# Group norm, deformable convolution, attention, gated feed-forward and a recurrent layer

A Trainium2 kernel in raw Bass, and a series of changes to it. Each change is traced through the code, then its result is given.

The kernel normalises the input and samples it with a deformable convolution. It then runs eight token blocks of attention and gated feed-forward, whose results feed a recurrent cell of 256 steps. Each engine has its own instruction stream, and counted semaphores such as `at_mm`, `s_max`, `gates` and `h_done` order reads and writes across streams. One loop, `for g in EVERY`, interleaves the cell step `g` with the stages of later token blocks, which start `LEAD + 2` steps ahead. The eight PSUM banks are first shared by the convolution and projection stages. In the step loop they become `b_ig`, `b_o`, `b_fill` and the attention banks, and `fill` adds zero matmuls into `b_fill` to keep TensorE busy.

## The inputs

The reference program's inputs, by name, type and shape:

~~~text
x: float32 [4, 16, 16, 64]
L0_conv_offset_w: float32 [3, 3, 64, 27]
L0_conv_offset_b: float32 [1, 1, 1, 27]
L0_conv_dcn_weight: float32 [64, 64, 3, 3]
L1_attn_w_qkv: float32 [768, 64]
L1_attn_w_out: float32 [64, 256]
L1_attn_b_out: float32 [64]
L1_attn_w1: float32 [256, 64]
L1_attn_wv: float32 [256, 64]
L1_attn_w2: float32 [64, 256]
L1_attn_ln1_g: float32 [64]
L1_attn_ln1_b: float32 [64]
L1_attn_ln2_g: float32 [64]
L1_attn_ln2_b: float32 [64]
L1_ffn_U_i: float32 [64, 64]
L1_ffn_V_i: float32 [64, 64]
L1_ffn_b_i: float32 [64]
L1_ffn_U_f: float32 [64, 64]
L1_ffn_V_f: float32 [64, 64]
L1_ffn_b_f: float32 [64]
L1_ffn_U_c: float32 [64, 64]
L1_ffn_V_c: float32 [64, 64]
L1_ffn_b_c: float32 [64]
L1_ffn_U_o: float32 [64, 64]
L1_ffn_V_o: float32 [64, 64]
L1_ffn_b_o: float32 [64]
~~~

## The kernel

This version passes the check below.

~~~python
from contextlib import ExitStack
import numpy as np
import concourse.bass as bass
from concourse import mybir
F32 = mybir.dt.float32
BF16 = mybir.dt.bfloat16
ALU = mybir.AluOpType
ACT = mybir.ActivationFunctionType
AX = mybir.AxisListType
P = 128
B, SIDE, C = 4, 16, 64
N = SIDE * SIDE
TAPS = 9
OFFS = 3 * TAPS
HALVES = N // P
HEADS, HD = 8, 32
HG = HEADS * HD // P
HPG = HEADS // HG
DFF = 256
FT = DFF // P
TT = 32
NT = N // TT
STEPS = TT
HC = C // 2
CHUNK = 16
LEAD = 38
OUT_LAG = 2
GN_EPS = LN_EPS = 1e-5
STEP_COLS = 1800
K_ID, K_PAIR, K_MASK, K_BASE, K_GRID = 0, 128, 256, 260, 296
K_END = 312
CW_OW, CW_DW = 0, TAPS * 2 * OFFS
CW_OB = CW_DW + TAPS * C
CW_END = CW_OB + 1
AW_QKV, AW_OUT, AW_W1, AW_WV = 0, 768, 768 + HG * C, 768 + HG * C + DFF
AW_W2 = AW_WV + DFF
AW_BO = AW_W2 + FT * C
AW_END = AW_BO + 1
LW_V, LW_U, LW_END = 0, 3 * C, 6 * C
VEC_BO, VEC_G1, VEC_B1, VEC_G2, VEC_B2 = range(5)
def hybrid_kernel(nc, x_fm2, x_fm, conv_w, attn_w, lstm_w, vecs, consts, out):
    ctx = ExitStack()
    with ctx:
        def sb(name, shape, dt=F32):
            return ctx.enter_context(nc.sbuf_tensor(name, shape, dt))
        def bank(name):
            return ctx.enter_context(nc.psum_tensor(name, [P, 512], F32))
        def sem(name):
            return ctx.enter_context(nc.semaphore(name))
        X2 = sb("X2", [P, 2, N])
        X = sb("X", [C, B, N])
        CW = sb("CW", [P, CW_END])
        AW = sb("AW", [P, AW_END])
        LW = sb("LW", [C + 1, LW_END])
        VEC = sb("VEC", [P, 5, C])
        K = sb("K", [P, K_END])
        ident = K[:, K_ID:K_ID + P]
        pair = K[:, K_PAIR:K_PAIR + P]
        head_mask = K[:, K_MASK:K_MASK + HPG]
        base = K[:, K_BASE:K_BASE + 36].rearrange("p (h k d) -> p h k d", h=2, d=2)
        grid = K[:, K_GRID:K_GRID + SIDE]
        OW = CW[:, CW_OW:CW_DW].rearrange("p (t o) -> p t o", t=TAPS)
        DW = CW[:, CW_DW:CW_OB]
        OB = CW[0:2 * OFFS, CW_OB:CW_OB + 1]
        gstat = sb("gstat", [P, 2, 6])
        gmv = sb("gmv", [P, 2, 2])
        gsq = sb("gsq", [P, 2, 1])
        gme = sb("gme", [P, 2, 2])
        gvar = sb("gvar", [P, 2, 1])
        grs = sb("grs", [P, 2, 1])
        XN = sb("XN", [P, 2, SIDE + 2, SIDE + 2])
        XC = sb("XC", [P, 2, N])
        OM = sb("OM", [2 * OFFS, 2, N])
        POS = sb("POS", [P, 2, B, TAPS, HALVES])
        MK = sb("MK", [P, B, TAPS, HALVES])
        HAT = sb("HAT", [P, 2, B, TAPS, HALVES, SIDE])
        A = sb("A", [P, 4, HALVES, N])
        AT = sb("AT", [P, 4, 2, HALVES, P])
        Z = sb("Z", [P, 2, B, TAPS, C])
        T0F = sb("T0F", [C, NT, B, TT])
        T0 = sb("T0", [P, NT, C])
        st0 = sb("st0", [P, NT, 6])
        mv0 = sb("mv0", [P, NT, 2])
        rs0 = sb("rs0", [P, NT, 1])
        Y = sb("Y", [P, NT, C])
        YB = sb("YB", [P, NT, C])
        TB = sb("TB", [P, NT, C])
        YF = sb("YF", [C, B, N])
        KF = sb("KF", [P, HG, B, N])
        V = sb("V", [P, B, HALVES, HEADS * HD])
        QB = sb("QB", [P, HG, B, HPG, TT])
        nmax = sb("nmax", [P, 2])
        rsum = sb("rsum", [P, 2])
        rinv = sb("rinv", [P, 2])
        E = sb("E", [P, 2, N])
        ET = sb("ET", [P, 2, HALVES, P])
        O = sb("O", [P, HG, B, TT])
        AY = sb("AY", [C, P])
        R1 = sb("R1", [P, C])
        R2 = sb("R2", [P, C])
        X1 = sb("X1", [P, C])
        GE = sb("GE", [P, FT, P])
        FF = sb("FF", [P, FT, P])
        st = sb("st", [P, 3, 6])
        mv = sb("mv", [P, 3, 2])
        rs = sb("rs", [P, 3, 1])
        half_neg = sb("half_neg", [P, NT])
        T1 = sb("T1", [P, NT, C])
        LN3 = sb("LN3", [P, C])
        XT = sb("XT", [C + 1, NT, B, TT])
        VW = sb("VW", [P, 3, C])
        UW = sb("UW", [C + 1, 3, C])
        H = sb("H", [P, STEPS, B])
        HF = sb("HF", [C, B, TT])
        SA = sb("SA", [C, 2, B, 4])
        CS = sb("CS", [C, B, 4])
        TO = sb("TO", [C, B])
        OUT = sb("OUT", [P, 2, C])
        FB = sb("FB", [P, 512], BF16)
        banks = [bank(f"bank{i}") for i in range(8)]
        b_misc, b_om, b_omt = banks[0], banks[1], banks[2]
        b_z = banks[3:7]
        b_at = banks[1:4]
        b_cv = banks[4:6]
        b_ig, b_o, b_fill, b_s0, b_s1, b_et, b_pv, b_t = banks
        b_s = [b_s0, b_s1]
        b_w = [b_pv, b_t]
        TC = b_o[0:C, 256:256 + B]
        ld_x, ld_x1, ld_cw, ld_aw, ld_lw, ld_k, ld_v, zeroed = (sem(n) for n in (
            "ld_x", "ld_x1", "ld_cw", "ld_aw", "ld_lw", "ld_k", "ld_v", "zeroed"))
        v_link = sem("v_link")
        p_link = sem("p_link")
        gn_sent, gn_avg, gn_var, gn_rs, xn_done, xc_done = (sem(n) for n in (
            "gn_sent", "gn_avg", "gn_var", "gn_rs", "xn_done", "xc_done"))
        om_mm, om_sb, omt_done, mask_act, mask_done, dist, hat_abs, hat_act, hat_done = (sem(n) for n in (
            "om_mm", "om_sb", "omt_done", "mask_act", "mask_done", "dist", "hat_abs", "hat_act", "hat_done"))
        z_mm, z_sb, a_done, at_mm, at_sb, cv_mm, t0f_done = (sem(n) for n in (
            "z_mm", "z_sb", "a_done", "at_mm", "at_sb", "cv_mm", "t0f_done"))
        t0_mm, t0_sb, ln0_mv, ln0_rs, y_done, yt_mm, yf_done, kv_mm, kv_sb, yb_done = (sem(n) for n in (
            "t0_mm", "t0_sb", "ln0_mv", "ln0_rs", "y_done", "yt_mm", "yf_done", "kv_mm", "kv_sb", "yb_done"))
        q_mm, q_done, s_mm, s_max, e_done, e_inv, e_norm, et_mm, et_sb, pv_mm, o_done = (sem(n) for n in (
            "q_mm", "q_done", "s_mm", "s_max", "e_done", "e_inv", "e_norm", "et_mm", "et_sb", "pv_mm", "o_done"))
        y_mm, r_done, ay_done, h_mm, ge_done, ff_done, ff_mm, t_mv, t_rs, t1_done, ln3_done, xt_mm, xt_done = (
            sem(n) for n in ("y_mm", "r_done", "ay_done", "h_mm", "ge_done", "ff_done", "ff_mm", "t_mv",
                             "t_rs", "t1_done", "ln3_done", "xt_mm", "xt_done"))
        t_link = sem("t_link")
        st_done = sem("st_done")
        tp_link = sem("tp_link")
        lw_done, ig_mm, o_mm, gates, o_gate, u_done, cell, tanh_c, h_done = (sem(n) for n in (
            "lw_done", "ig_mm", "o_mm", "gates", "o_gate", "u_done", "cell", "tanh_c", "h_done"))
        hf_done, out_mm, out_add, stored = (sem(n) for n in ("hf_done", "out_mm", "out_add", "stored"))
        block = ctx.enter_context(nc.Block())
        GROUPS = [(b, k) for b in range(B) for k in range(TAPS)]
        UNITS = [(hg, b) for hg in range(HG) for b in range(B)]
        NU = len(UNITS)
        LAST = NT * STEPS
        def start(m):
            return m * STEPS - LEAD
        def at(g):
            return [(m, g - start(m)) for m in range(NT) if -2 <= g - start(m) < LEAD]
        def leaving(g):
            m, o = divmod(g - OUT_LAG, STEPS)
            return m - 1 if o == 0 and 1 <= m <= NT else None
        EVERY = range(start(0) - 2, LAST + 8)
        @block.sync
        def _(sp):
            sp.dma_start(X2[:], x_fm2).then_inc(ld_x, 16)
            sp.dma_start(CW[:], conv_w).then_inc(ld_cw, 16)
            sp.dma_start(AW[:], attn_w).then_inc(ld_aw, 16)
            sp.dma_start(VEC[:], vecs.rearrange("(o v) c -> o v c", o=1).to_broadcast([P, 5, C])).then_inc(ld_v, 16)
            for m in range(NT):
                sp.wait_ge(out_add, m + 1)
                if m >= 1:
                    sp.wait_ge(stored, 16 * B * m)
                for b in range(B):
                    sp.dma_start(out[b, m * TT:(m + 1) * TT, :], OUT[TT * b:TT * (b + 1), m % 2, :]).then_inc(stored, 16)
            sp.wait_ge(stored, NT * 16 * B)
        @block.gpsimd
        def _(pool):
            def link(ins, n=[0]):
                n[0] += 1
                ins.then_inc(p_link, 1)
                pool.wait_ge(p_link, n[0])
            nc.gpsimd.memset(XN[:], 0.0).then_inc(zeroed, 1)
            nc.gpsimd.memset(half_neg[:], -0.5).then_inc(zeroed, 1)
            nc.gpsimd.memset(H[:], 0.0).then_inc(zeroed, 1)
            nc.gpsimd.memset(VW[:], 0.0).then_inc(zeroed, 1)
            nc.gpsimd.memset(XT[:], 1.0).then_inc(zeroed, 1)
            nc.gpsimd.memset(SA[:], 1.0).then_inc(zeroed, 1)
            nc.gpsimd.memset(CS[:], 0.0).then_inc(zeroed, 1)
            nc.gpsimd.memset(FB[:], 0.0).then_inc(zeroed, 1)
            nc.gpsimd.memset(QB[:], 0.0).then_inc(zeroed, 1)
            pool.wait_ge(zeroed, 9)
            nc.gpsimd.memset(SA[:, :, :, 0], 0.0).then_inc(zeroed, 1)
            pool.wait_ge(gn_var, 1)
            link(nc.gpsimd.tensor_scalar(gvar[:], gvar[:], GN_EPS, None, ALU.add))
            nc.gpsimd.tensor_tensor(grs[:, :, 0], gvar[:, :, 0], half_neg[:, 0:2], ALU.pow).then_inc(gn_rs, 1)
            pool.wait_ge(ld_lw, 16)
            for g, s in ((0, 0.5), (1, 1.0), (2, 0.5)):
                nc.gpsimd.tensor_scalar(VW[0:C, g, :], LW[0:C, LW_V + C * g:LW_V + C * (g + 1)], 0.5 * s, None,
                                        ALU.mult).then_inc(lw_done, 1)
                nc.gpsimd.tensor_scalar(UW[:, g, :], LW[:, LW_U + C * g:LW_U + C * (g + 1)], s, None,
                                        ALU.mult).then_inc(lw_done, 1)
            pool.wait_ge(ln0_mv, NT)
            link(nc.gpsimd.tensor_scalar(rs0[:, :, 0], mv0[:, :, 1], LN_EPS, None, ALU.add))
            nc.gpsimd.tensor_tensor(rs0[:, :, 0], rs0[:, :, 0], half_neg[:], ALU.pow).then_inc(ln0_rs, 1)
            pool.wait_ge(ld_v, 16)
            pool.wait_ge(t0_sb, 1)
            nc.gpsimd.tensor_tensor(TB[:], T0[:], VEC[:, VEC_B2:VEC_B2 + 1, :].to_broadcast([P, NT, C]),
                                    ALU.add).then_inc(yb_done, 1)
            pool.wait_ge(y_done, NT)
            nc.gpsimd.tensor_tensor(YB[:], Y[:], VEC[:, VEC_BO:VEC_BO + 1, :].to_broadcast([P, NT, C]),
                                    ALU.add).then_inc(yb_done, 1)
            for g in EVERY:
                for m, o in at(g):
                    if o in (24, 29, 32):
                        j = (24, 29, 32).index(o)
                        i = 3 * m + j + 1
                        pool.wait_ge(t_mv, i)
                        nc.gpsimd.tensor_scalar(rs[:, j, :], mv[:, j, 1:2], LN_EPS, None, ALU.add).then_inc(tp_link, 1)
                        pool.wait_ge(tp_link, i)
                        nc.gpsimd.tensor_tensor(rs[:, j, :], rs[:, j, :], half_neg[:, 0:1], ALU.pow).then_inc(t_rs, 1)
                if g > 0 and g % STEPS == 0 and g <= LAST:
                    m = g // STEPS - 1
                    if m >= 1:
                        pool.wait_ge(out_mm, m)
                    pool.wait_ge(h_done, g)
                    nc.gpsimd.tensor_copy(HF[:, :, 0:STEPS - 1], H[0:C, 1:STEPS, :].rearrange("p s b -> p b s")
                                          ).then_inc(hf_done, 1)
                    nc.gpsimd.tensor_copy(HF[:, :, STEPS - 1], H[0:C, 0, :]).then_inc(hf_done, 1)
        @block.tensor
        def _(pe):
            pe.wait_ge(ld_k, 16)
            pe.wait_ge(gn_sent, 2)
            nc.tensor.matmul(b_misc[:, 0:4], pair, gme[:].rearrange("p j s -> p (j s)"),
                             start=True, stop=True).then_inc(gn_avg, 1)
            pe.wait_ge(ld_cw, 16)
            pe.wait_ge(xn_done, 2)
            for t in range(TAPS):
                dy, dx = t // 3, t % 3
                mm = nc.tensor.matmul(b_om[0:2 * OFFS, :].rearrange("p (j y x) -> p j y x", j=2, y=SIDE), OW[:, t, :],
                                      XN[:, :, dy:dy + SIDE, dx:dx + SIDE], start=(t == 0), stop=(t == TAPS - 1))
            mm.then_inc(om_mm, 1)
            def z(i):
                b, pt = divmod(i, 2)
                r = slice(C * (b % 2), C * (b % 2) + C)
                if i >= 2:
                    pe.wait_ge(z_sb, 2 * (i - 1))
                for m in range(2):
                    nc.tensor.matmul(b_z[2 * (i % 2) + m][:, 0:288],
                                     XC[r, b // 2, P * pt:P * (pt + 1)], DW[r, 288 * m:288 * (m + 1)],
                                     start=True, stop=True).then_inc(z_mm, 1)
            pe.wait_ge(xc_done, 2)
            z(0)
            z(1)
            pe.wait_ge(om_sb, 1)
            for i in range(4):
                j, h = divmod(i, 2)
                mm = nc.tensor.transpose(b_omt[:, 54 * i:54 * (i + 1)], OM[:, j, P * h:P * (h + 1)],
                                         ident[0:54, 0:54])
            mm.then_inc(omt_done, 1)
            for i in range(2, 2 * B):
                z(i)
            def turn(g):
                pe.wait_ge(a_done, g + 1)
                if g == 0:
                    pe.wait_ge(dist, B)
                    pe.wait_ge(z_sb, 4 * B)
                if g >= 3:
                    pe.wait_ge(at_sb, g - 2)
                for pt in range(2):
                    for h in range(HALVES):
                        q = 2 * pt + h
                        mm = nc.tensor.transpose(b_at[g % 3][:, P * q:P * (q + 1)],
                                                 A[:, g % 4, h, P * pt:P * (pt + 1)], ident)
                mm.then_inc(at_mm, 1)
            def gather(g):
                b, k = GROUPS[g]
                pe.wait_ge(at_sb, g + 1)
                if k == 0 and b >= 2:
                    pe.wait_ge(t0f_done, 2 * (b - 1))
                for pt in range(2):
                    mm = nc.tensor.matmul(b_cv[b % 2][C * pt:C * (pt + 1), 0:N], Z[:, pt, b, k, :],
                                          AT[:, g % 4, pt, :, :], start=(k == 0), stop=(k == TAPS - 1))
                mm.then_inc(cv_mm, 1)
            for g in range(len(GROUPS) + 1):
                if g < len(GROUPS):
                    turn(g)
                if g >= 1:
                    gather(g - 1)
            pe.wait_ge(t0f_done, 2 * B)
            for n in range(NT):
                mm = nc.tensor.transpose(b_misc[:, C * n:C * (n + 1)], T0F[:, n, :, :].rearrange("p b t -> p (b t)"), ident[0:C, 0:C])
            mm.then_inc(t0_mm, 1)
            for i in range(2):
                for n in range(4 * i, 4 * i + 4):
                    pe.wait_ge(y_done, n + 1)
                    mm = nc.tensor.transpose(banks[1 + i][0:C, P * (n % 4):P * (n % 4 + 1)], Y[:, n, :], ident)
                mm.then_inc(yt_mm, 1)
            pe.wait_ge(ld_aw, 16)
            pe.wait_ge(yf_done, 2)
            for i in range(4):
                hg, m = divmod(i, 2)
                nc.tensor.matmul(banks[3 + i][:], AW[0:C, AW_QKV + 256 + P * hg:AW_QKV + 256 + P * (hg + 1)],
                                 YF[:, 2 * m:2 * m + 2, :], start=True, stop=True).then_inc(kv_mm, 1)
            for i in range(4):
                if i == 3:
                    pe.wait_ge(kv_sb, 1)
                bk = [banks[7], banks[1], banks[2], banks[3]][i]
                for h in range(HALVES):
                    mm = nc.tensor.matmul(bk[:, 256 * h:256 * (h + 1)], YF[:, i, P * h:P * (h + 1)],
                                          AW[0:C, AW_QKV + 512:AW_QKV + 768], start=True, stop=True)
                mm.then_inc(kv_mm, 1)
            pe.wait_ge(kv_sb, 8)
            def queries(m):
                if m >= 1:
                    pe.wait_ge(et_sb, NU * m)
                for hg in range(HG):
                    mm = nc.tensor.matmul(b_et[:, P * hg:P * (hg + 1)], AW[0:C, AW_QKV + P * hg:AW_QKV + P * (hg + 1)],
                                          YF[:, :, TT * m:TT * (m + 1)], start=True, stop=True)
                mm.then_inc(q_mm, 1)
                return 4 * HG * P
            def scores(m, u):
                hg, b = UNITS[u]
                i = NU * m + u
                if b == 0:
                    pe.wait_ge(q_done, NU * m + HPG * (hg + 1))
                if i >= 2:
                    pe.wait_ge(e_done, i - 1)
                nc.tensor.matmul(b_s[i % 2][:, 0:N], QB[:, hg, b, :, :].rearrange("p h t -> p (h t)"), KF[:, hg, b, :],
                                 start=True, stop=True).then_inc(s_mm, 1)
                return 4 * N
            def turn_probs(m, u):
                i = NU * m + u
                if u == 0:
                    pe.wait_ge(q_done, NU * (m + 1))
                elif i >= 1:
                    pe.wait_ge(et_sb, i)
                pe.wait_ge(e_norm, i + 1)
                for h in range(HALVES):
                    mm = nc.tensor.transpose(b_et[:, P * h:P * (h + 1)], E[:, i % 2, P * h:P * (h + 1)], ident)
                mm.then_inc(et_mm, 1)
                return 4 * P
            def weigh(m, u):
                hg, b = UNITS[u]
                i = NU * m + u
                pe.wait_ge(et_sb, i + 1)
                if u == 0 and m >= 1:
                    pe.wait_ge(o_done, NU * (m - 1) + HPG)
                if u == B and m >= 1:
                    pe.wait_ge(xt_done, m)
                if u == B and m >= 2:
                    pe.wait_ge(out_add, m - 1)
                for h in range(HALVES):
                    mm = nc.tensor.matmul(b_w[hg][:, P * b:P * (b + 1)], V[:, b, h, P * hg:P * (hg + 1)],
                                          ET[:, i % 2, h, :], start=(h == 0), stop=(h == HALVES - 1),
                                          skip_group_check=True)
                mm.then_inc(pv_mm, 1)
                return 4 * HALVES * P
            def project(m):
                pe.wait_ge(o_done, NU * (m + 1))
                for hg in range(HG):
                    nc.tensor.matmul(b_t[:, 0:C], O[:, hg, :, :].rearrange("p b t -> p (b t)"),
                                     AW[:, AW_OUT + C * hg:AW_OUT + C * (hg + 1)], start=(hg == 0), stop=(hg == HG - 1))
                for hg in range(HG):
                    mm = nc.tensor.matmul(b_t[0:C, P:2 * P], AW[:, AW_OUT + C * hg:AW_OUT + C * (hg + 1)],
                                          O[:, hg, :, :], start=(hg == 0), stop=(hg == HG - 1))
                mm.then_inc(y_mm, 1)
                return 4 * HG * 2 * P
            def widen(m):
                pe.wait_ge(ay_done, m + 1)
                pe.wait_ge(r_done, 2 * m + 1)
                for j in range(2 * FT):
                    mm = nc.tensor.matmul(b_t[:, P * j:P * (j + 1)], AW[0:C, AW_W1 + P * j:AW_W1 + P * (j + 1)],
                                          AY[:], start=True, stop=True)
                mm.then_inc(h_mm, 1)
                return 4 * 2 * FT * P
            def narrow(m):
                pe.wait_ge(ff_done, m + 1)
                for j in range(FT):
                    mm = nc.tensor.matmul(b_t[:, 0:C], FF[:, j, :], AW[:, AW_W2 + C * j:AW_W2 + C * (j + 1)],
                                          start=(j == 0), stop=(j == FT - 1))
                mm.then_inc(ff_mm, 1)
                return 4 * FT * P
            def turn_input(m):
                pe.wait_ge(ln3_done, m + 1)
                nc.tensor.transpose(b_t[0:C, 0:P], LN3[:], ident).then_inc(xt_mm, 1)
                return 2 * P
            def turn_states(m):
                pe.wait_ge(hf_done, 2 * (m + 1))
                pe.wait_ge(xt_done, min(m + 2, NT))
                nc.tensor.transpose(b_t[:, 0:C], HF[:].rearrange("p b s -> p (b s)"), ident[0:C, 0:C]).then_inc(out_mm, 1)
                return 2 * P
            def beside(g):
                cols = 0
                for m, o in at(g):
                    if o == -2:
                        cols += queries(m)
                    if o in range(0, 2 * NU, 2):
                        cols += scores(m, o // 2)
                    if o in range(3, 3 + 2 * NU, 2):
                        cols += turn_probs(m, (o - 3) // 2)
                    if o in range(5, 5 + 2 * NU, 2):
                        cols += weigh(m, (o - 5) // 2)
                    if o == 22:
                        cols += project(m)
                    if o == 24:
                        cols += widen(m)
                    if o == 27:
                        cols += narrow(m)
                    if o == 34:
                        cols += turn_input(m)
                if leaving(g) is not None:
                    cols += turn_states(leaving(g))
                return cols
            def preload(s, gate, dst, width, off, first):
                m, c = divmod(s // CHUNK, STEPS // CHUNK)
                o = dst[0:C, 0:CHUNK * width].rearrange("p (s q) -> p s q", q=width)[:, :, off:off + B]
                r = XT[:, m, :, CHUNK * c:CHUNK * (c + 1)].rearrange("p b s -> p s b")
                nc.tensor.matmul(o, UW[:, gate, :], r, start=first, stop=True, skip_group_check=True)
            def preload_ig(s):
                if s >= 1:
                    pe.wait_ge(gates, s)
                pe.wait_ge(xt_done, s // STEPS + 1)
                preload(s, 0, b_ig, 2 * B, 0, True)
                preload(s, 1, b_ig, 2 * B, B, False)
            def fill(cols):
                while cols >= 128:
                    n = min(cols, 512)
                    nc.tensor.matmul(b_fill[:, 0:n], FB[:, 0:P], FB[:, 0:n], start=True, stop=True)
                    cols -= n
            for g in EVERY:
                if g == 0:
                    pe.wait_ge(lw_done, 6)
                    pe.wait_ge(zeroed, 10)
                    preload_ig(0)
                if 0 <= g < LAST:
                    sc = g % CHUNK
                    if g >= 1:
                        pe.wait_ge(h_done, g)
                    for gate in range(2):
                        for r in (slice(0, HC), slice(HC, C)):
                            mm = nc.tensor.matmul(b_ig[r, 8 * sc + 4 * gate:8 * sc + 4 * gate + 4], VW[:, gate, r],
                                                  H[:, g % STEPS, :], start=False, stop=True, skip_group_check=True)
                    mm.then_inc(ig_mm, 1)
                    if sc == 0:
                        preload(g, 2, b_o, B, 0, True)
                    nc.tensor.matmul(b_o[0:C, 4 * sc:4 * sc + 4], VW[:, 2, :], H[:, g % STEPS, :], start=False,
                                     stop=True, skip_group_check=True).then_inc(o_mm, 1)
                cols = beside(g) - 1500 * any(o in (2, 26) for m, o in at(g))
                if 0 <= g < LAST:
                    if (g + 1) % CHUNK == 0 and g + 1 < LAST:
                        fill(STEP_COLS // 3 - cols)
                        preload_ig(g + 1)
                    else:
                        fill(STEP_COLS - cols)
        @block.scalar
        def _(act):
            act.dma_start(K[:], consts).then_inc(ld_k, 16)
            act.dma_start(X[:], x_fm).then_inc(ld_x1, 16)
            act.dma_start(LW[:], lstm_w).then_inc(ld_lw, 16)
            act.wait_ge(gn_rs, 1)
            act.wait_ge(xn_done, 2)
            for j in range(2):
                nc.scalar.copy(XC[:, j, :].rearrange("p (y x) -> p y x", y=SIDE), XN[:, j, 1:SIDE + 1, 1:SIDE + 1]
                               ).then_inc(xc_done, 1)
            def z_out(i):
                b, pt = divmod(i, 2)
                for m in range(2):
                    act.wait_ge(z_mm, 2 * i + m + 1)
                    nc.scalar.copy(Z[:, pt, b, :, :].rearrange("p k f -> p (k f)")[:, 288 * m:288 * (m + 1)],
                                   b_z[2 * (i % 2) + m][:, 0:288]).then_inc(z_sb, 1)
            act.wait_ge(om_mm, 1)
            nc.scalar.activation(OM[:].rearrange("p j q -> p (j q)"), b_om[0:2 * OFFS, :], ACT.Identity, bias=OB
                                 ).then_inc(om_sb, 1)
            z_out(0)
            z_out(1)
            act.wait_ge(omt_done, 1)
            for i in range(4):
                j, h = divmod(i, 2)
                src = b_omt[:, 54 * i:54 * (i + 1)].rearrange("p (b o) -> p b o", b=2)[:, :, 18:27]
                nc.scalar.activation(MK[:, 2 * j:2 * j + 2, :, h], src, ACT.Tanh, scale=0.5).then_inc(mask_act, 1)
            for b in range(B):
                v = HAT[:, :, b, :, :, :].rearrange("p d k h v -> p d (k h v)")
                act.wait_ge(dist, b + 1)
                nc.scalar.activation(v, v, ACT.Abs).then_inc(hat_abs, 1)
                act.wait_ge(hat_abs, b + 1)
                nc.scalar.activation(v, v, ACT.Relu, bias=1.0, scale=-1.0).then_inc(hat_act, 1)
                if b < 3:
                    z_out(2 * b + 2)
                    z_out(2 * b + 3)
            for g in range(len(GROUPS)):
                act.wait_ge(at_mm, g + 1)
                if g >= 4:
                    act.wait_ge(cv_mm, g - 3)
                nc.scalar.copy(AT[:, g % 4, :, :, :].rearrange("p a h q -> p (a h q)"), b_at[g % 3][:]
                               ).then_inc(at_sb, 1)
            act.wait_ge(t0_mm, 1)
            nc.scalar.copy(T0[:].rearrange("p n c -> p (n c)"), b_misc[:]).then_inc(t0_sb, 1)
            for i in range(2):
                act.wait_ge(yt_mm, i + 1)
                nc.scalar.copy(YF[:, :, P * i:P * (i + 1)].rearrange("p b (n t) -> p n b t", n=4),
                               banks[1 + i][0:C, :].rearrange("p (n b t) -> p n b t", n=4, b=B)).then_inc(yf_done, 1)
            for i in range(8):
                act.wait_ge(kv_mm, i + 1)
                if i < 4:
                    hg, m = divmod(i, 2)
                    nc.scalar.copy(KF[:, hg, 2 * m:2 * m + 2, :].rearrange("p b q -> p (b q)"), banks[3 + i][:]
                                   ).then_inc(kv_sb, 1)
                else:
                    bk = [banks[7], banks[1], banks[2], banks[3]][i - 4]
                    nc.scalar.copy(V[:, i - 4, :, :].rearrange("p h d -> p (h d)"), bk[:]).then_inc(kv_sb, 1)
            def blocks(m, hg):
                act.wait_ge(q_mm, m + 1)
                if m >= 1:
                    act.wait_ge(s_mm, NU * m)
                for h in range(HPG):
                    r = slice(HD * h, HD * (h + 1))
                    nc.scalar.mul(QB[r, hg, :, h, :], b_et[r, P * hg:P * (hg + 1)].rearrange("p (b t) -> p b t", b=B),
                                  HD ** -0.5).then_inc(q_done, 1)
            def exponents(m, u):
                i = NU * m + u
                act.wait_ge(s_max, i + 1)
                if i >= 2:
                    act.wait_ge(et_mm, i - 1)
                nc.scalar.activation(E[:, i % 2, :], b_s[i % 2][:, 0:N], ACT.Exp, bias=nmax[:, i % 2:i % 2 + 1],
                                     accum_out=rsum[:, i % 2:i % 2 + 1]).then_inc(e_done, 1)
            def turned(m, u):
                i = NU * m + u
                act.wait_ge(et_mm, i + 1)
                if i >= 2:
                    act.wait_ge(pv_mm, i - 1)
                nc.scalar.copy(ET[:, i % 2, :, :].rearrange("p h q -> p (h q)"), b_et[:, 0:N]).then_inc(et_sb, 1)
            def gelu(m):
                act.wait_ge(h_mm, m + 1)
                nc.scalar.activation(GE[:].rearrange("p j q -> p (j q)"), b_t[:, 0:FT * P], ACT.Gelu).then_inc(ge_done, 1)
            act.wait_ge(zeroed, 10)
            for g in EVERY:
                if 0 <= g < LAST:
                    sc = g % CHUNK
                    act.wait_ge(ig_mm, g + 1)
                    nc.scalar.activation(SA[:, :, :, 2], b_ig[0:C, 8 * sc:8 * sc + 8].rearrange("p (g b) -> p g b", g=2),
                                         ACT.Tanh).then_inc(gates, 1)
                    act.wait_ge(o_mm, g + 1)
                    nc.scalar.activation(TO[:], b_o[0:C, 4 * sc:4 * sc + 4], ACT.Tanh).then_inc(o_gate, 1)
                    act.wait_ge(cell, g + 1)
                    nc.scalar.activation(TC, CS[:, :, 3], ACT.Tanh, scale=0.5).then_inc(tanh_c, 1)
                for m, o in at(g):
                    if o in (-1, 0):
                        blocks(m, o + 1)
                    if o in range(1, 1 + 2 * NU, 2):
                        exponents(m, (o - 1) // 2)
                    if o in range(4, 4 + 2 * NU, 2):
                        turned(m, (o - 4) // 2)
                    if o == 25:
                        gelu(m)
        @block.vector
        def _(dve):
            def link(ins, n=[0]):
                n[0] += 1
                ins.then_inc(v_link, 1)
                dve.wait_ge(v_link, n[0])
            dve.wait_ge(ld_x, 16)
            for j in range(2):
                ins = nc.vector.bn_stats(gstat[:, j, :], X2[:, j, :])
            link(ins)
            for j in range(2):
                ins = nc.vector.bn_aggr(gmv[:, j, :], gstat[:, j, :])
            link(ins)
            nc.vector.tensor_copy(gme[:, :, 0:1], gmv[:, :, 0:1]).then_inc(gn_sent, 1)
            link(nc.vector.tensor_tensor(gsq[:], gmv[:, :, 0:1], gmv[:, :, 0:1], ALU.mult))
            nc.vector.tensor_tensor(gme[:, :, 1:2], gsq[:], gmv[:, :, 1:2], ALU.add).then_inc(gn_sent, 1)
            dve.wait_ge(gn_avg, 1)
            link(nc.vector.tensor_copy(gmv[:].rearrange("p j s -> p (j s)"), b_misc[:, 0:4]))
            link(nc.vector.tensor_tensor(gsq[:], gmv[:, :, 0:1], gmv[:, :, 0:1], ALU.mult))
            nc.vector.tensor_tensor(gvar[:], gmv[:, :, 1:2], gsq[:], ALU.subtract).then_inc(gn_var, 1)
            dve.wait_ge(zeroed, 1)
            dve.wait_ge(gn_rs, 1)
            for j in range(2):
                nc.vector.tensor_scalar(XN[:, j, 1:SIDE + 1, 1:SIDE + 1],
                                        X2[:, j, :].rearrange("p (y x) -> p y x", y=SIDE),
                                        gmv[:, j, 0:1], grs[:, j, :], ALU.subtract, ALU.mult).then_inc(xn_done, 1)
            dve.wait_ge(ld_k, 16)
            dve.wait_ge(omt_done, 1)
            dve.wait_ge(mask_act, 4)
            for i in range(4):
                j, h = divmod(i, 2)
                src = b_omt[:, 54 * i:54 * (i + 1)].rearrange("p (b o) -> p b o", b=2)[:, :, 0:18].rearrange(
                    "p b (k d) -> p b k d", d=2)
                for bb in range(2):
                    ins = nc.vector.tensor_tensor(POS[:, :, 2 * j + bb, :, h].rearrange("p d k -> p k d"),
                                                  src[:, bb], base[:, h], ALU.add)
            link(ins)
            pos = POS[:].rearrange("p d b k h -> p (d b k h)")
            nc.vector.tensor_scalar(MK[:], MK[:], 0.5, 0.5, ALU.mult, ALU.add)
            link(nc.vector.tensor_scalar(pos, pos, 0.0, float(SIDE + 1), ALU.max, ALU.min))
            for b in range(B):
                kh = TAPS * HALVES
                p_b = POS[:, :, b, :, :].rearrange("p d k h -> p d (k h)")
                nc.vector.tensor_tensor(HAT[:, :, b, :, :, :].rearrange("p d k h v -> p d (k h) v"),
                                        p_b[:, :, :, None].to_broadcast([P, 2, kh, SIDE]),
                                        grid[:, None, None, :].to_broadcast([P, 2, kh, SIDE]),
                                        ALU.subtract).then_inc(dist, 1)
            def masked(b):
                dve.wait_ge(hat_act, b + 1)
                v = HAT[:, 0, b, :, :, :].rearrange("p k h v -> p (k h) v")
                m = MK[:, b, :, :].rearrange("p k h -> p (k h)")
                link(nc.vector.tensor_tensor(v, v, m[:, :, None].to_broadcast([P, TAPS * HALVES, SIDE]), ALU.mult))
            def sampled(b):
                dve.wait_ge(cv_mm, TAPS * (b + 1))
                if b == 0:
                    dve.wait_ge(ld_x1, 16)
                low, high = (b_cv[b % 2][C * i:C * (i + 1), 0:N].rearrange("p (n t) -> p n t", t=TT) for i in range(2))
                nc.vector.tensor_tensor(T0F[:, :, b, :], low, X[:, b, :].rearrange("p (n t) -> p n t", t=TT), ALU.add
                                        ).then_inc(t0f_done, 1)
                dve.wait_ge(t0f_done, 2 * b + 1)
                nc.vector.tensor_tensor(T0F[:, :, b, :], high, T0F[:, :, b, :], ALU.add).then_inc(t0f_done, 1)
            for g, (b, k) in enumerate(GROUPS):
                if k == 0:
                    masked(b)
                if g >= 4:
                    dve.wait_ge(at_mm, g - 3)
                sh = [P, HALVES, SIDE, SIDE]
                nc.vector.tensor_tensor(A[:, g % 4, :, :].rearrange("p h (y x) -> p h y x", y=SIDE),
                                        HAT[:, 0, b, k, :, :, None].to_broadcast(sh),
                                        HAT[:, 1, b, k, :, None, :].to_broadcast(sh), ALU.mult).then_inc(a_done, 1)
                if k == 7 and b >= 1:
                    sampled(b - 1)
            sampled(B - 1)
            dve.wait_ge(t0_sb, 1)
            for n in range(NT):
                ins = nc.vector.bn_stats(st0[:, n, :], T0[:, n, :])
            link(ins)
            for n in range(NT):
                nc.vector.bn_aggr(mv0[:, n, :], st0[:, n, :]).then_inc(ln0_mv, 1)
            dve.wait_ge(ln0_rs, 1)
            for n in range(NT):
                nc.vector.tensor_scalar(Y[:, n, :], T0[:, n, :], mv0[:, n, 0:1], rs0[:, n, :], ALU.subtract,
                                        ALU.mult).then_inc(y_done, 1)
            dve.wait_ge(yb_done, 2)
            def largest(m, u):
                i = NU * m + u
                dve.wait_ge(s_mm, i + 1)
                nc.vector.tensor_reduce(nmax[:, i % 2:i % 2 + 1], b_s[i % 2][:, 0:N], AX.X, ALU.max, negate=True
                                        ).then_inc(s_max, 1)
            def inverse_sum(m, u):
                i = NU * m + u
                dve.wait_ge(e_done, i + 1)
                nc.vector.reciprocal(rinv[:, i % 2:i % 2 + 1], rsum[:, i % 2:i % 2 + 1]).then_inc(e_inv, 1)
            def normalised(m, u):
                i = NU * m + u
                dve.wait_ge(e_inv, i + 1)
                nc.vector.tensor_scalar(E[:, i % 2, :], E[:, i % 2, :], rinv[:, i % 2:i % 2 + 1], None, ALU.mult
                                        ).then_inc(e_norm, 1)
            def head_out(m, hg, h):
                dve.wait_ge(pv_mm, NU * m + B * (hg + 1))
                r = slice(HD * h, HD * (h + 1))
                nc.vector.tensor_copy(O[r, hg, :, :], b_w[hg][r, :].rearrange("p (b h t) -> p b h t", b=B, h=HPG)[:, :, h, :]
                                      ).then_inc(o_done, 1)
            def norm_stats(m, j, src):
                nc.vector.bn_stats(st[:, j, :], src).then_inc(st_done, 1)
            def norm_aggr(m, j):
                dve.wait_ge(st_done, 3 * m + j + 1)
                nc.vector.bn_aggr(mv[:, j, :], st[:, j, :]).then_inc(t_mv, 1)
            def norm_apply(m, j, dst, src):
                dve.wait_ge(t_rs, 3 * m + j + 1)
                return nc.vector.tensor_scalar(dst, src, mv[:, j, 0:1], rs[:, j, :], ALU.subtract, ALU.mult)
            def first(g):
                for m, o in at(g):
                    if o in range(1, 1 + 2 * NU, 2):
                        largest(m, (o - 1) // 2)
                    if o in range(2, 2 + 2 * NU, 2):
                        inverse_sum(m, (o - 2) // 2)
                    if o == 23:
                        dve.wait_ge(y_mm, m + 1)
                        nc.vector.tensor_scalar(AY[:], b_t[0:C, P:2 * P], AW[0:C, AW_BO:AW_BO + 1], None, ALU.add
                                                ).then_inc(ay_done, 1)
                    if o == 25:
                        norm_apply(m, 0, X1[:], R1[:]).then_inc(t_link, 1)
                    if o == 26:
                        dve.wait_ge(ge_done, m + 1)
                        nc.vector.tensor_tensor(FF[:].rearrange("p j q -> p (j q)"), b_t[:, FT * P:2 * FT * P],
                                                GE[:].rearrange("p j q -> p (j q)"), ALU.mult).then_inc(ff_done, 1)
                    if o == 28:
                        dve.wait_ge(ff_mm, m + 1)
                        dve.wait_ge(t_link, 5 * m + 3)
                        nc.vector.tensor_tensor(R2[:], b_t[:, 0:C], X1[:], ALU.add).then_inc(r_done, 1)
                    if o == 30:
                        norm_apply(m, 1, R2[:], R2[:]).then_inc(t_link, 1)
                    if o == 31:
                        dve.wait_ge(t_link, 5 * m + 5)
                        nc.vector.tensor_tensor(T1[:, m, :], R2[:], TB[:, m, :], ALU.add).then_inc(t1_done, 1)
                    if o == 33:
                        norm_apply(m, 2, LN3[:], T1[:, m, :]).then_inc(ln3_done, 1)
                    if o == 36:
                        dve.wait_ge(xt_mm, m + 1)
                        nc.vector.tensor_copy(XT[0:C, m, :, :].rearrange("p b t -> p (b t)"), b_t[0:C, 0:P]
                                              ).then_inc(xt_done, 1)
                if leaving(g - 1) is not None:
                    m = leaving(g - 1)
                    dve.wait_ge(out_mm, m + 1)
                    if m >= 2:
                        dve.wait_ge(stored, 16 * B * (m - 1))
                    nc.vector.scalar_tensor_tensor(out=OUT[:, m % 2, :], in0=b_t[:, 0:C], scalar=0.5, in1=T1[:, m, :],
                                                   op0=ALU.mult, op1=ALU.add).then_inc(out_add, 1)
            def second(g):
                for m, o in at(g):
                    if o in range(2, 2 + 2 * NU, 2):
                        normalised(m, (o - 2) // 2)
                    if o == 20:
                        head_out(m, 1, 0)
                        head_out(m, 1, 1)
                    if o == 21:
                        head_out(m, 1, 3)
                    if o == 23:
                        nc.vector.tensor_tensor(R1[:], b_t[:, 0:C], YB[:, m, :], ALU.add).then_inc(r_done, 1)
                    if o == 24:
                        norm_aggr(m, 0)
                    if o == 29:
                        norm_aggr(m, 1)
                    if o == 32:
                        norm_aggr(m, 2)
            def third(g):
                for m, o in at(g):
                    if o in range(12, 12 + HPG):
                        head_out(m, 0, o - 12)
                    if o == 20:
                        head_out(m, 1, 2)
                    if o == 23:
                        dve.wait_ge(r_done, 2 * m + 1)
                        norm_stats(m, 0, R1[:])
                    if o == 25:
                        dve.wait_ge(t_link, 5 * m + 1)
                        nc.vector.tensor_tensor(X1[:], X1[:], VEC[:, VEC_G1, :], ALU.mult).then_inc(t_link, 1)
                    if o == 26:
                        dve.wait_ge(t_link, 5 * m + 2)
                        nc.vector.tensor_tensor(X1[:], X1[:], VEC[:, VEC_B1, :], ALU.add).then_inc(t_link, 1)
                    if o == 28:
                        dve.wait_ge(r_done, 2 * m + 2)
                        norm_stats(m, 1, R2[:])
                    if o == 30:
                        dve.wait_ge(t_link, 5 * m + 4)
                        nc.vector.tensor_tensor(R2[:], R2[:], VEC[:, VEC_G2, :], ALU.mult).then_inc(t_link, 1)
                    if o == 31:
                        dve.wait_ge(t1_done, m + 1)
                        norm_stats(m, 2, T1[:, m, :])
            for g in EVERY:
                cell_step = 0 <= g < LAST
                first(g)
                if cell_step:
                    if g >= 1:
                        dve.wait_ge(h_done, g)
                    nc.vector.scalar_tensor_tensor(out=SA[:, 0, :, 3], in0=H[0:C, g % STEPS, :], scalar=0.5,
                                                   in1=CS[:, :, 3], op0=ALU.mult, op1=ALU.mult).then_inc(u_done, 1)
                second(g)
                if cell_step:
                    dve.wait_ge(gates, g + 1)
                    dve.wait_ge(u_done, g + 1)
                    nc.vector.tensor_tensor_scan(CS[:].rearrange("p b q -> p (b q)"),
                                                 SA[:, 0, :, :].rearrange("p b q -> p (b q)"),
                                                 SA[:, 1, :, :].rearrange("p b q -> p (b q)"), 0.0,
                                                 op0=ALU.add, op1=ALU.mult).then_inc(cell, 1)
                third(g)
                if cell_step:
                    dve.wait_ge(tanh_c, g + 1)
                    dve.wait_ge(o_gate, g + 1)
                    if g % STEPS == 0 and g >= STEPS:
                        dve.wait_ge(hf_done, 2 * (g // STEPS))
                    nc.vector.scalar_tensor_tensor(out=H[0:C, (g + 1) % STEPS, :], in0=TO[:], scalar=1.0, in1=TC,
                                                   op0=ALU.add, op1=ALU.mult).then_inc(h_done, 1)
def shape_constants():
    k = np.zeros((P, K_END), np.float32)
    p = np.arange(P)
    k[p, K_ID + p] = 1.0
    k[:, K_PAIR:K_PAIR + P] = np.where(p[:, None] // 2 == p[None, :] // 2, 0.5, 0.0)
    k[:, K_MASK:K_MASK + HPG] = np.where(p[:, None] // HD == np.arange(HPG)[None, :], HD ** -0.5, 0.0)
    base = np.zeros((P, HALVES, TAPS, 2), np.float32)
    for h in range(HALVES):
        for t in range(TAPS):
            base[:, h, t, 0] = (P * h + p) // SIDE + 1 + t // 3 - 1
            base[:, h, t, 1] = p % SIDE + 1 + t % 3 - 1
    k[:, K_BASE:K_BASE + 36] = base.reshape(P, 36)
    k[:, K_GRID:K_GRID + SIDE] = np.arange(1, SIDE + 1)
    return k
def packed(i):
    f = {n: np.asarray(a) for n, a in i.items()}
    x = f["x"].reshape(B // 2, 2, N, C)
    a = {}
    a["x_fm2"] = np.ascontiguousarray(x.transpose(1, 3, 0, 2).reshape(P, 2, N))
    a["x_fm"] = np.ascontiguousarray(f["x"].reshape(B, N, C).transpose(2, 0, 1))
    cw = np.zeros((P, CW_END), np.float32)
    ow = f["L0_conv_offset_w"].reshape(TAPS, C, OFFS).transpose(1, 0, 2)
    dw = f["L0_conv_dcn_weight"].transpose(1, 2, 3, 0).reshape(C, TAPS * C)
    for h in range(2):
        r = slice(C * h, C * (h + 1))
        cw[r, 0:CW_DW].reshape(C, TAPS, 2, OFFS)[:, :, h, :] = ow
        cw[r, CW_DW:CW_OB] = dw
        cw[OFFS * h:OFFS * (h + 1), CW_OB] = f["L0_conv_offset_b"].reshape(OFFS)
    a["conv_w"] = cw
    aw = np.zeros((P, AW_END), np.float32)
    aw[0:C, AW_QKV:AW_OUT] = f["L1_attn_w_qkv"].T
    aw[:, AW_OUT:AW_W1] = f["L1_attn_w_out"].T.reshape(HG, P, C).transpose(1, 0, 2).reshape(P, HG * C)
    aw[0:C, AW_W1:AW_WV] = f["L1_attn_w1"].T
    aw[0:C, AW_WV:AW_W2] = f["L1_attn_wv"].T
    aw[:, AW_W2:AW_BO] = f["L1_attn_w2"].T.reshape(FT, P, C).transpose(1, 0, 2).reshape(P, FT * C)
    aw[0:C, AW_BO] = f["L1_attn_b_out"]
    a["attn_w"] = aw
    lw = np.zeros((C + 1, LW_END), np.float32)
    for j, g in enumerate("ico"):
        lw[0:C, LW_V + C * j:LW_V + C * (j + 1)] = f[f"L1_ffn_V_{g}"]
        lw[0:C, LW_U + C * j:LW_U + C * (j + 1)] = f[f"L1_ffn_U_{g}"]
        lw[C, LW_U + C * j:LW_U + C * (j + 1)] = f[f"L1_ffn_b_{g}"]
    a["lstm_w"] = lw
    a["vecs"] = np.stack([f[f"L1_attn_{n}"] for n in ("b_out", "ln1_g", "ln1_b", "ln2_g", "ln2_b")])
    a["consts"] = shape_constants()
    return a
def kernel(**inputs):
    import concourse.bacc as _bacc
    from concourse.bass_utils import run_bass_kernel_spmd as _run
    nc = _bacc.Bacc("TRN2", target_bir_lowering=False, num_devices=1)
    arrays = packed(inputs)
    args = [nc.dram_tensor(f"in_{n}", a.shape, F32, kind="ExternalInput").ap() for n, a in arrays.items()]
    out = nc.dram_tensor("out_0_dram", (B, N, C), F32, kind="ExternalOutput").ap()
    hybrid_kernel(nc, *args, out)
    r = _run(nc, [{f"in_{n}": a for n, a in arrays.items()}], core_ids=[0])
    return r.results[0]["out_0_dram"].reshape(B, SIDE, SIDE, C)
~~~

## The check

Each version is built for the chip and then run in the instruction-level simulator with its race detector on. The run must end, and the outputs must be finite and agree with the reference within bounds. A version can fail by a data race (a PSUM bank conflict among them), a semaphore race, a deadlock, NaN or inf, wrong values, a read of memory that it has not written, or a refusal by the build. The simulator fills memory that was never written with NaN and refuses most reads of bytes that still belong to an earlier tile.

## Change 1, to the kernel above

~~~diff
--- before.py
+++ after.py
@@ -113,7 +113,6 @@
         H = sb("H", [P, STEPS, B])
         HF = sb("HF", [C, B, TT])
         SA = sb("SA", [C, 2, B, 4])
-        CS = sb("CS", [C, B, 4])
         TO = sb("TO", [C, B])
         OUT = sb("OUT", [P, 2, C])
         FB = sb("FB", [P, 512], BF16)
@@ -125,7 +124,8 @@
         b_ig, b_o, b_fill, b_s0, b_s1, b_et, b_pv, b_t = banks
         b_s = [b_s0, b_s1]
         b_w = [b_pv, b_t]
-        TC = b_o[0:C, 256:256 + B]
+        CS = b_fill[0:C, 0:4 * B].rearrange("p (b q) -> p b q", q=4)
+        TC = b_fill[0:C, 4 * B:5 * B]
         ld_x, ld_x1, ld_cw, ld_aw, ld_lw, ld_k, ld_v, zeroed = (sem(n) for n in (
             "ld_x", "ld_x1", "ld_cw", "ld_aw", "ld_lw", "ld_k", "ld_v", "zeroed"))
         v_link = sem("v_link")
@@ -148,6 +148,7 @@
         tp_link = sem("tp_link")
         lw_done, ig_mm, o_mm, gates, o_gate, u_done, cell, tanh_c, h_done = (sem(n) for n in (
             "lw_done", "ig_mm", "o_mm", "gates", "o_gate", "u_done", "cell", "tanh_c", "h_done"))
+        cs_zero = sem("cs_zero")
         hf_done, out_mm, out_add, stored = (sem(n) for n in ("hf_done", "out_mm", "out_add", "stored"))
         block = ctx.enter_context(nc.Block())
         GROUPS = [(b, k) for b in range(B) for k in range(TAPS)]
@@ -187,10 +188,9 @@
             nc.gpsimd.memset(VW[:], 0.0).then_inc(zeroed, 1)
             nc.gpsimd.memset(XT[:], 1.0).then_inc(zeroed, 1)
             nc.gpsimd.memset(SA[:], 1.0).then_inc(zeroed, 1)
-            nc.gpsimd.memset(CS[:], 0.0).then_inc(zeroed, 1)
             nc.gpsimd.memset(FB[:], 0.0).then_inc(zeroed, 1)
             nc.gpsimd.memset(QB[:], 0.0).then_inc(zeroed, 1)
-            pool.wait_ge(zeroed, 9)
+            pool.wait_ge(zeroed, 8)
             nc.gpsimd.memset(SA[:, :, :, 0], 0.0).then_inc(zeroed, 1)
             pool.wait_ge(gn_var, 1)
             link(nc.gpsimd.tensor_scalar(gvar[:], gvar[:], GN_EPS, None, ALU.add))
@@ -427,12 +427,12 @@
             def fill(cols):
                 while cols >= 128:
                     n = min(cols, 512)
-                    nc.tensor.matmul(b_fill[:, 0:n], FB[:, 0:P], FB[:, 0:n], start=True, stop=True)
+                    nc.tensor.matmul(b_fill[C:P, 0:n], FB[:, 0:C], FB[:, 0:n], start=True, stop=True)
                     cols -= n
             for g in EVERY:
                 if g == 0:
                     pe.wait_ge(lw_done, 6)
-                    pe.wait_ge(zeroed, 10)
+                    pe.wait_ge(zeroed, 9)
                     preload_ig(0)
                 if 0 <= g < LAST:
                     sc = g % CHUNK
@@ -534,7 +534,7 @@
             def gelu(m):
                 act.wait_ge(h_mm, m + 1)
                 nc.scalar.activation(GE[:].rearrange("p j q -> p (j q)"), b_t[:, 0:FT * P], ACT.Gelu).then_inc(ge_done, 1)
-            act.wait_ge(zeroed, 10)
+            act.wait_ge(zeroed, 9)
             for g in EVERY:
                 if 0 <= g < LAST:
                     sc = g % CHUNK
@@ -638,6 +638,7 @@
                 nc.vector.tensor_scalar(Y[:, n, :], T0[:, n, :], mv0[:, n, 0:1], rs0[:, n, :], ALU.subtract,
                                         ALU.mult).then_inc(y_done, 1)
             dve.wait_ge(yb_done, 2)
+            nc.vector.memset(CS, 0.0).then_inc(cs_zero, 1)
             def largest(m, u):
                 i = NU * m + u
                 dve.wait_ge(s_mm, i + 1)
@@ -750,13 +751,15 @@
                 if cell_step:
                     if g >= 1:
                         dve.wait_ge(h_done, g)
+                    else:
+                        dve.wait_ge(cs_zero, 1)
                     nc.vector.scalar_tensor_tensor(out=SA[:, 0, :, 3], in0=H[0:C, g % STEPS, :], scalar=0.5,
                                                    in1=CS[:, :, 3], op0=ALU.mult, op1=ALU.mult).then_inc(u_done, 1)
                 second(g)
                 if cell_step:
                     dve.wait_ge(gates, g + 1)
                     dve.wait_ge(u_done, g + 1)
-                    nc.vector.tensor_tensor_scan(CS[:].rearrange("p b q -> p (b q)"),
+                    nc.vector.tensor_tensor_scan(CS.rearrange("p b q -> p (b q)"),
                                                  SA[:, 0, :, :].rearrange("p b q -> p (b q)"),
                                                  SA[:, 1, :, :].rearrange("p b q -> p (b q)"), 0.0,
                                                  op0=ALU.add, op1=ALU.mult).then_inc(cell, 1)
~~~

This change moves `CS` and `TC` into partitions 0 to 63 of `b_fill`, narrows `fill` to partitions `C:P`, and has VectorE clear `CS` under a new semaphore `cs_zero`. Two things are to be checked: whether `fill` and the users of `CS` and `TC` keep to different quadrants of the bank, and whether the memset of `CS` is ordered after the last earlier use of `banks[2]`.

`b_fill` is `banks[2]`. `CS` takes columns 0 to 15 and `TC` columns 16 to 19 of partitions 0 to 63, which are quadrants 0 and 1. `fill` writes `b_fill[C:P, 0:n]`, partitions 64 to 127, quadrants 2 and 3. Inside the step loop the two stay apart.

`banks[2]` has an earlier user. `bk = [banks[7], banks[1], banks[2], banks[3]][i]` makes TensorE write V there for `i == 2`, on all 128 partitions. The memset stands behind `dve.wait_ge(yb_done, 2)`. GpSimd raises `yb_done` after waits on `t0_sb` and on `y_done`, and `y_done` is VectorE's own count. The newest TensorE work behind the memset is therefore the `T0F` transposes of `t0_mm`. The V matmuls come later on TensorE, and VectorE's next wait on TensorE, `dve.wait_ge(s_mm, i + 1)`, stands after the memset.

The Trainium skill's page "PSUM — Partial Sum Buffer" forbids two engines in one bank and quadrant at once. The memset and the V matmul share quadrants 0 and 1 with no order between them, a data race.

Verdict: it fails with a data race.

Result: the version failed with a data race.

~~~text
PsumBankConflict: PSUM bank conflict (core 0): DVE WRITE(bank2) and the earlier PE WRITE(bank2) both use PSUM bank 2, partitions 0-31, and nothing orders them: the earlier instruction is PE instruction #271 and engine DVE is only synchronized with PE instructions through #254. Two engines may not access one 2048-byte PSUM bank within the same 32-partition quadrant at the same time, reads included and whether or not their bytes overlap (here partitions 0-127 on PE and 0-63 on DVE): the bank is one single-ported RAM per partition and the hardware does not arbitrate. On trn2 the NEFF runs to completion and NRT reports TRAINIUM_NC_ERROR_TYPE_PSUM_COLLISION (NRT_EXEC_COMPLETED_WITH_ERR, code 1004), a colliding read can return corrupted data and a colliding Activation or DVE write is mostly dropped; measured for every pairing of a PE write, an Activation read or write and a DVE read or write in one block, clean across quadrants and across banks. Order the two with a semaphore wait, or put them on different banks. (neuron-cc's scheduler fences such pairs, in a pass concourse does not run; Tile serializes the accesses to each PSUM bank.)
[cut]
~~~

## Change 2, to the kernel above

~~~diff
--- before.py
+++ after.py
@@ -534,7 +534,7 @@
             def gelu(m):
                 act.wait_ge(h_mm, m + 1)
                 nc.scalar.activation(GE[:].rearrange("p j q -> p (j q)"), b_t[:, 0:FT * P], ACT.Gelu).then_inc(ge_done, 1)
-            act.wait_ge(zeroed, 10)
+            act.wait_ge(zeroed, 9)
             for g in EVERY:
                 if 0 <= g < LAST:
                     sc = g % CHUNK
~~~

This change lowers the count of `zeroed` that ScalarE awaits before its step loop from 10 to 9. Two things are to be checked: whether ScalarE's writes to `SA[:, :, :, 2]` are safe beside the memset of `SA[:, :, :, 0]`, and whether the scan's read of `SA` is still ordered after that memset by some other chain of waits.

GpSimd issues nine memsets that each add 1 to `zeroed`, passes `pool.wait_ge(zeroed, 9)`, and only then issues the memset of `SA[:, :, :, 0]`, the tenth. A count of 9 therefore means that the first nine are complete, `SA[:]`, `CS[:]` and `QB[:]` among them. ScalarE's first writes in the loop go to `QB`, which is covered. Its write to `SA[:, :, :, 2]` touches other bytes than column 0. It also stands behind `act.wait_ge(ig_mm, g + 1)`, and TensorE raises `ig_mm` to 1 only after `pe.wait_ge(zeroed, 10)`.

The scan reads both planes of `SA` in full, column 0 included, and it stands behind `dve.wait_ge(gates, g + 1)`. `gates` reaches 1 with ScalarE's tanh into `SA`, which waited for `ig_mm` to reach 1. The chain is the tenth memset, `zeroed` at 10, TensorE's matmuls, `ig_mm`, `gates`, then the scan. The zeros in column 0 that restart the scan for each batch are in place at the first step.

Verdict: it passes the check.

Result: the version passed the check.

## Change 3, to the kernel above

~~~diff
--- before.py
+++ after.py
@@ -85,7 +85,7 @@
         Y = sb("Y", [P, NT, C])
         YB = sb("YB", [P, NT, C])
         TB = sb("TB", [P, NT, C])
-        YF = sb("YF", [C, B, N])
+        YF = sb("YF", [P, B, N])
         KF = sb("KF", [P, HG, B, N])
         V = sb("V", [P, B, HALVES, HEADS * HD])
         QB = sb("QB", [P, HG, B, HPG, TT])
@@ -95,7 +95,7 @@
         E = sb("E", [P, 2, N])
         ET = sb("ET", [P, 2, HALVES, P])
         O = sb("O", [P, HG, B, TT])
-        AY = sb("AY", [C, P])
+        AY = sb("AY", [P, P])
         R1 = sb("R1", [P, C])
         R2 = sb("R2", [P, C])
         X1 = sb("X1", [P, C])
@@ -113,9 +113,9 @@
         H = sb("H", [P, STEPS, B])
         HF = sb("HF", [C, B, TT])
         SA = sb("SA", [C, 2, B, 4])
-        CS = sb("CS", [C, B, 4])
         TO = sb("TO", [C, B])
         OUT = sb("OUT", [P, 2, C])
+        scrap = sb("scrap", [1, 1])
         FB = sb("FB", [P, 512], BF16)
         banks = [bank(f"bank{i}") for i in range(8)]
         b_misc, b_om, b_omt = banks[0], banks[1], banks[2]
@@ -125,7 +125,8 @@
         b_ig, b_o, b_fill, b_s0, b_s1, b_et, b_pv, b_t = banks
         b_s = [b_s0, b_s1]
         b_w = [b_pv, b_t]
-        TC = b_o[0:C, 256:256 + B]
+        CS = b_o[C:P, 0:4 * B].rearrange("p (b q) -> p b q", q=4)
+        TC = b_o[C:P, 4 * B:5 * B]
         ld_x, ld_x1, ld_cw, ld_aw, ld_lw, ld_k, ld_v, zeroed = (sem(n) for n in (
             "ld_x", "ld_x1", "ld_cw", "ld_aw", "ld_lw", "ld_k", "ld_v", "zeroed"))
         v_link = sem("v_link")
@@ -148,6 +149,8 @@
         tp_link = sem("tp_link")
         lw_done, ig_mm, o_mm, gates, o_gate, u_done, cell, tanh_c, h_done = (sem(n) for n in (
             "lw_done", "ig_mm", "o_mm", "gates", "o_gate", "u_done", "cell", "tanh_c", "h_done"))
+        cs_zero = sem("cs_zero")
+        ld_dw, fb_zero = sem("ld_dw"), sem("fb_zero")
         hf_done, out_mm, out_add, stored = (sem(n) for n in ("hf_done", "out_mm", "out_add", "stored"))
         block = ctx.enter_context(nc.Block())
         GROUPS = [(b, k) for b in range(B) for k in range(TAPS)]
~~~

This change widens `YF` and `AY` to `P` partitions, adds `scrap` and three semaphores, and redefines `CS` and `TC` as slices of `b_o` on partitions `C:P`. Two things are to be checked: whether every engine whose instructions name `CS` or `TC` can access PSUM, and whether those slices hold their values beside the other uses of `banks[1]`.

`b_o` is `banks[1]`, which `bank` creates with `nc.psum_tensor`, so `CS` is now a slice of PSUM. VectorE writes it in the scan and ScalarE reads it in the `tanh_c` activation, and both engines have access to PSUM. The GpSimd block still holds `nc.gpsimd.memset(CS[:], 0.0).then_inc(zeroed, 1)`. The Trainium skill's page "PSUM — Partial Sum Buffer" states that GpSimd can neither read nor write PSUM and that the compiler rejects such an operand. The build refuses the kernel at this memset.

In the step loop TensorE writes `b_o[0:C, ...]`, partitions 0 to 63, so the new slices on partitions 64 to 127 lie in other quadrants. Before the loop, however, the V matmuls for `i == 1` write `banks[1]` on all 128 partitions, columns 0 to 511. The memset is among the first instructions of GpSimd's stream and waits for nothing, so those values would replace its zeros, and the first read of `CS[:, :, 3]` would take V data. The refusal comes before any instruction executes.

Verdict: the build refuses it.

Result: the version was refused by the build.

~~~text
ValueError: I-112 (InstMemset): outs[0], tensor 'bank1', is in PSUM, which the Pool engine (nc.gpsimd) cannot read or write, and the compiler refuses it. Issue this instruction on nc.vector or nc.scalar, or give it a tensor in SBUF
  line 827, in kernel: hybrid_kernel(nc, *args, out)
  line 181, in hybrid_kernel: @block.gpsimd
  line 193, in _: nc.gpsimd.memset(CS[:], 0.0).then_inc(zeroed, 1)
~~~
